# A change to a kernel

A Trainium2 kernel in raw Bass. Each change is traced through the code before it is run; then its result is given, and at the end why.

## The inputs

From the reference program:

~~~python
kernel_name = 'mk_adj_preln_d2_adj_64_abb032'
_drawn_inputs = setup_inputs
def setup_inputs(seed: int = 0):
    np.random.seed(seed)
    _w = jnp.asarray
    def _rec_inputs():
        import jax
        import jax.numpy as jnp
        _gk = jax.random.key(seed)
        x = -0.006082 + 1.001 * jax.random.normal(jax.random.fold_in(_gk, 1), (8192, 64), jnp.float32)
        _a = jax.random.bernoulli(jax.random.fold_in(_gk, 2), 0.000976562, (8192, 8192))
        _a = jnp.logical_or(_a, jnp.swapaxes(_a, -1, -2))
        _a = jnp.logical_or(_a, jnp.eye(8192, dtype=bool))
        adj = _a.astype(jnp.int32)
        return x, adj
    x, adj = _rec_inputs()
    def _L0_gnn_setup():
        import jax, jax.numpy as jnp
        import numpy as np
        ALPHA = 0.2
        NEG_INF = -9000000000000000.0
        key = jax.random.key(seed)
        k1, k2, k3, k4 = jax.random.split(key, 4)
        N, F_IN, F_OUT = (1024, 64, 64)
        h = jax.random.normal(k1, (N, F_IN), dtype=jnp.float32)
        adj = jax.random.randint(k2, (N, N), 0, 2, dtype=jnp.int32)
        lim_W = 1.414 * np.sqrt(6.0 / (F_IN + F_OUT))
        W = jax.random.uniform(k3, (F_IN, F_OUT), minval=-lim_W, maxval=lim_W, dtype=jnp.float32)
        lim_a = 1.414 * np.sqrt(6.0 / (2 * F_OUT + 1))
        a = jax.random.uniform(k4, (2 * F_OUT, 1), minval=-lim_a, maxval=lim_a, dtype=jnp.float32)
        return {'h': h, 'adj': adj, 'W': W, 'a': a}
    _L0_gnn_all = _L0_gnn_setup()
    _L0_gnn_in = {k: v for k, v in _L0_gnn_all.items() if k in ('W', 'a', )}
    del _L0_gnn_all
    def _L1_gnn_setup():
        import jax, jax.numpy as jnp
        import numpy as np
        N = 8192
        F_IN = 64
        F_OUT = 64
        ALPHA = 0.2
        NEG_INF = -9000000000000000.0
        key = jax.random.key(seed)
        k1, k2, k3, k4 = jax.random.split(key, 4)
        h = jax.random.normal(k1, (N, F_IN), dtype=jnp.float32)
        adj = jax.random.randint(k2, (N, N), 0, 2, dtype=jnp.int32)
        W = jax.random.normal(k3, (F_OUT, F_IN), dtype=jnp.float32) * (1.0 / np.sqrt(F_IN))
        a = jax.random.normal(k4, (2 * F_OUT,), dtype=jnp.float32) * (1.0 / np.sqrt(2 * F_OUT))
        return {'h': h, 'adj': adj, 'W': W, 'a': a}
    _L1_gnn_all = _L1_gnn_setup()
    _L1_gnn_in = {k: v for k, v in _L1_gnn_all.items() if k in ('W', 'a', )}
    del _L1_gnn_all
    return {
        "x": x,
        "adj": adj,
        "L0_gnn_W": _L0_gnn_in["W"],
        "L0_gnn_a": _L0_gnn_in["a"],
        "L1_gnn_W": _L1_gnn_in["W"],
        "L1_gnn_a": _L1_gnn_in["a"],
    }
def setup_inputs(seed=0):
    import zlib
    import numpy as np
    out = dict(_drawn_inputs(seed))
    spreads = {}
    factors = {}
    for name, (base, spread) in spreads.items():
        noise = np.random.default_rng([zlib.crc32(name.encode()), seed]).standard_normal(out[name].shape)
        drawn = base * np.exp(spread * noise) if base else spread * noise
        out[name] = jnp.asarray(drawn.astype(out[name].dtype))
    for name, factor in factors.items():
        out[name] = (out[name] * factor).astype(out[name].dtype)
    return out
~~~

## The kernel

This version passes the check below. Parts that the changes do not touch are left out, as marked.

~~~python
from contextlib import ExitStack
import numpy as np
import concourse.bass as bass
from concourse import mybir
ALU = mybir.AluOpType
ACT = mybir.ActivationFunctionType
AX = mybir.AxisListType
F32 = mybir.dt.float32
BF16 = mybir.dt.bfloat16
FP16 = mybir.dt.float16
FP8 = mybir.dt.float8e4
I32 = mybir.dt.int32
U16 = mybir.dt.uint16
U8 = mybir.dt.uint8
P = 128
LEAK = 0.2
EPS = 1e-5
BITS = 16
MARK = 0x40
MARKS = 0x4040
STEEP = 1e20
SPREAD = 12.0
TALL = 16.0
SEED = 2.0 ** -80
FAR = 1e30
def gat2_kernel(nc, x, adj, w0, a0, w1, a1, out):
    N, F = x.shape
    TILES = N // P
    GT = 4
    GROUP = GT * P
    GROUPS = N // GROUP
    GTS = (4, 8)
    LGROUPS = tuple(TILES // gt for gt in GTS)
    CTS = (8, 4)
    CHUNKS = tuple(TILES // ct for ct in CTS)
    UTS = (32, 16)
    UNPACKED = 2
    CPU = 4
    BLOCK = CTS[0] * GTS[0] * P
    LAYER = (0, LGROUPS[0] * CHUNKS[0])
    WPT = P // BITS
    LW = 1024
    LT = LW // P
    STEPS = N // LW
    GSTEPS = GT * STEPS
    PACE = GSTEPS // CHUNKS[0]
    AHEAD = 6 * PACE
    NAT = 8
    STAGES = 8
    OWN_BANKS = 2
    H = F + 1
    PARTS = 2
    PIECE = PARTS * H
    COLS = (0, PIECE, 2 * PIECE, 3 * PIECE)
    TOP = 2.0 ** 14
    QT = TILES // 4
    QB = QT // GT
    SB = 8
    SPLITS = TILES // SB
    TOG = 4
    EARLY = 3
    SPANS = (((0, 4),), ((0, EARLY), (EARLY, 4)))
    TURN = (0, 4)
    PROJ = (2, 6)
    ALL = 2 * GSTEPS
    FINISH = 6
# ... lines 67 to 69 left out
    def steps_at(c, limit):
        return [s for s in range(AHEAD + c * PACE, AHEAD + (c + 1) * PACE) if s < limit]
    def words_at(c, limit):
        done = [s + 1 for s in range(AHEAD + (c - 2) * PACE, AHEAD + (c - 1) * PACE) if (s + 1) % STEPS == 0]
        return [d // STEPS - 1 for d in done if d <= limit]
    def own_tiles(L, g, c):
        if L == 1:
            return int(c % 4 != 3 and not (isinstance(g, int) and g == 0 and c < 4))
        return int(c % 2 == 1 or (isinstance(g, int) and g >= GROUPS - 2))
# ... lines 79 to 91 left out
    def chunk(L, g, c):
        return g * CHUNKS[L] + (LAYER[L] + c)
    def where(L, r, e, side):
        if L == 0:
            return r, e
        q = 2 * r + e
        early = q < 3 * OWN_BANKS
        return q // 3 + (6 if early and side else 0), q % 3
    def last_in_bank(L, r, side):
        bank = where(L, r, 1, side)[0]
        return max(k for k in range(GTS[L]) if bank in (where(L, k, 0, side)[0], where(L, k, 1, side)[0]))
    with ExitStack() as ctx:
        def sb(name, shape, dt):
            return ctx.enter_context(nc.sbuf_tensor(name, shape, dt))
        def sem(name):
            return ctx.enter_context(nc.semaphore(name))
        x1 = nc.dram_tensor("x1_scratch", (N, F), F32)
        s_dram = nc.dram_tensor("s_scratch", (2, N), F32)
        d_dram = nc.dram_tensor("d_scratch", (2, N), F32)
        y_general = nc.dram_tensor("y_general", (2, N, F), F32)
        psum = ctx.enter_context(nc.psum_tensor("psum", [P, 8, 512], F32))
# ... lines 113 to 149 left out
        uv = sb("uv", [P, 2, TILES], F32)
# ... lines 151 to 163 left out
        def later(width):
            at[0] += width
            assert at[0] <= (STAGES + NAT) * LW // 2
            return stage_f[:, at[0] - width:at[0]]
# ... lines 168 to 172 left out
        sums_of = (sums0, sums1)
        total_of = (total0, total1)
        x_tiles = (x_tile0, x_tile1)
        y_tiles = (y_tile0, y_tile1)
        hneg_of = (hneg0, hneg1)
        th_of = (th0, th1)
        ex_of = (ex0, ex1)
        tmp_of = (tmp0, tmp1)
        rden_of = (rden0, rden1)
# ... lines 182 to 199 left out
        LC = 8
        vlow = toggle[:, :].bitcast(F32).rearrange("p (c j) -> p c j", j=LW)
        vhigh = work_f[:, TILES * F:2 * TILES * F].rearrange("p (c j) -> p c j", j=LW)
        scores = [vlow[:, c, :] if c < LC // 2 else vhigh[:, c - LC // 2, :] for c in range(LC)]
        nat = natural.rearrange("p s w -> p (s w)").bitcast(U8)
        adj_chunk = nat[:, 0:4 * LW].bitcast(I32)
        masked_d = nat[:, 0:4 * LW].bitcast(F32)
        d_row = nat[:, 4 * LW:8 * LW].bitcast(F32)
        leaked = d_row
# ... lines 209 to 211 left out
        chunk_max = small[:, 2 * P:2 * P + LC]
        chunk_sum = small[:, 2 * P + LC:2 * P + 2 * LC]
        col = [small[:, 3 * P + k:3 * P + k + 1] for k in range(6)]
        s_cur, row_max, row_leak, minus_max, row_sum, row_inv = col
# ... lines 216 to 256 left out
        chunk_used = sem("chunk_used")
        unpacked = sem("unpacked")
        anded = sem("anded")
        masks_ready = sem("masks_ready")
        bank_done = sem("bank_done")
        bank_free = sem("bank_free")
        sums_free = sem("sums_free")
        neg_ready = sem("neg_ready")
        tanh_ready = sem("tanh_ready")
        finish_step = sem("finish_step")
        y_ready = sem("y_ready")
        xt_in = sem("xt_in")
        y_stored = sem("y_stored")
        def pair(name):
            return [sem(f"{name}_{l}") for l in range(2)]
        unsafe_ready = sem("unsafe_ready")
        gen_d_turn = pair("gen_d_turn")
        gen_d_copied = pair("gen_d_copied")
        gen_d_stored = pair("gen_d_stored")
        gen_x_in = pair("gen_x_in")
        gen_in = pair("gen_in")
        gen_masked = pair("gen_masked")
        gen_scores = pair("gen_scores")
        gen_probs = pair("gen_probs")
        gen_turned = pair("gen_turned")
        gen_lhs = pair("gen_lhs")
        gen_mm = pair("gen_mm")
        gen_neg = pair("gen_neg")
        gen_tanh = pair("gen_tanh")
        gen_y = pair("gen_y")
        gen_y_stored = pair("gen_y_stored")
        gen_fixed = pair("gen_fixed")
        gen_step = pair("gen_step")
        def when_unsafe(eng, L, body):
            eng.wait_ge(unsafe_ready, L + 1)
            flag_value = eng.value_load(unsafe[0:1, L:L + 1], min_val=0, max_val=2)
            with eng.If(flag_value > 0):
                body()
        def settled(eng):
            eng.sem_inc(apart, 1)
        adj_t = adj.rearrange("(r p) (l w) -> r p l w", p=P, w=LW)
        block = ctx.enter_context(nc.Block())
        src_of = [x, x1[:, :]]
        dst_of = [x1[:, :], out]
        @block.sync
        def _(sp):
# ... lines 303 to 307 left out
            def load_x(L, q0, q1):
                src = src_of[L].rearrange("(t p) f -> p t f", p=P)
                for q in range(q0, q1):
                    sp.dma_start(xall[L][:, q * QT:(q + 1) * QT, :], src[:, q * QT:(q + 1) * QT, :]).then_inc(x_in[q], 16)
            def store_s(L):
                sp.wait_ge(s_copied, L + 1)
                sp.dma_start(s_dram[L].rearrange("(t p) -> t p", p=P), s_turned).then_inc(s_stored, 16)
                sp.wait_ge(s_stored, 16 * (L + 1))
            def move(L, g):
                gg = g + L * LGROUPS[0]
                gt = GTS[L]
                src = src_of[L].rearrange("(t p) f -> p t f", p=P)
                dst = dst_of[L].rearrange("(t p) f -> p t f", p=P)
                if not (isinstance(g, int) and gg == 0):
                    sp.wait_ge(finish_step, gg * FINISH)
                settled(sp)
                sp.dma_start(x_tiles[L][:, :, :], src[:, bass.ds(g * gt, gt), :]).then_inc(xt_in, 16)
                sp.wait_ge(y_ready, gg + 1)
                settled(sp)
                sp.dma_start(dst[:, bass.ds(g * gt, gt), :], y_tiles[L][:, :, :]).then_inc(y_stored, 16)
                sp.wait_ge(y_stored, (gg + 1) * 16)
                settled(sp)
            def load_row(L, g):
                gg = g + L * LGROUPS[0]
                rows = GTS[L] * P
                if not (isinstance(g, int) and g + L == 0):
                    sp.wait_ge(row_in, gg * 16)
                into = s_rows[L]
                sp.dma_start(into[:, g % 2, :] if isinstance(g, int) else into[:, bass.ds(g % 2, 1), :].rearrange("p o i -> p (o i)"),
                             s_dram[L:L + 1, bass.ds(g * rows, rows)].to_broadcast((P, rows))).then_inc(row_in, 16)
            def general(L):
                sp.wait_ge(gen_d_copied[L], 1)
                sp.dma_start(d_dram[L].rearrange("(t p) -> t p", p=P), d_turned).then_inc(gen_d_stored[L], 16)
                sp.wait_ge(gen_d_stored[L], 16)
                with sp.Fori(0, TILES) as r:
                    sp.dma_start(x_gen, src_of[L].rearrange("(t p) f -> t p f", p=P)[bass.ds(r, 1)]
                                 .rearrange("t p f -> (t p) f")).then_inc(gen_x_in[L], 16)
                    for c in range(LC):
                        sp.wait_ge(gen_masked[L], r * LC + (c + 1))
                        settled(sp)
                        sp.dma_start(adj_chunk, adj_t[bass.ds(r, 1), :, c, :].rearrange("r p w -> (r p) w")
                                     ).then_inc(gen_in[L], 16)
                        sp.dma_start(d_row, d_dram[L:L + 1, c * LW:(c + 1) * LW].to_broadcast((P, LW))
                                     ).then_inc(gen_in[L], 16)
                    sp.wait_ge(gen_y[L], r + 1)
                    settled(sp)
                    sp.dma_start(y_general[L].rearrange("(t p) f -> t p f", p=P)[bass.ds(r, 1)]
                                 .rearrange("t p f -> (t p) f"), y_gen).then_inc(gen_y_stored[L], 16)
                    sp.wait_ge(gen_y_stored[L], (r + 1) * 16)
                    settled(sp)
            def replace(L, q0, q1, nth):
                rows = slice(q0 * QT * P, q1 * QT * P)
                sp.dma_start(dst_of[L][rows, :], y_general[L][rows, :]).then_inc(gen_fixed[L], 16)
                sp.wait_ge(gen_fixed[L], 16 * nth)
            load_x(0, 0, 4)
# ... lines 363 to 368 left out
            with sp.Fori(2, GROUPS) as g:
                sp.wait_ge(masks_ready, (g - 1) * CHUNKS[0])
                settled(sp)
                load_row(0, g)
# ... lines 373 to 378 left out
            when_unsafe(sp, 0, lambda: replace(0, EARLY, 4, 2))
            load_x(1, EARLY, 4)
            store_s(1)
            when_unsafe(sp, 1, lambda: general(1))
            load_row(1, 0)
            load_row(1, 1)
            with sp.Fori(2, LGROUPS[1]) as g:
                sp.wait_ge(masks_ready, (g - 1) * CHUNKS[1] + LAYER[1])
                settled(sp)
                load_row(1, g)
                move(1, g - 2)
            move(1, LGROUPS[1] - 2)
            move(1, LGROUPS[1] - 1)
            when_unsafe(sp, 1, lambda: replace(1, 0, 4, 1))
        @block.scalar
        def _(act):
            act.sem_inc(stored, 2)
            act.sem_inc(bank_free, GT)
            def store_words(g, k):
                r = g * GT + k
                act.wait_ge(packed, (r + 1) * STEPS + NAT)
                settled(act)
                nc.scalar.copy(words[:, :, bass.ds(r * WPT, WPT)],
                               psum[:, 4 + k % 2, 0:TILES * WPT].rearrange("p (t w) -> p t w", t=TILES)
                               ).then_inc(stored, 1)
            def square_of(L, q):
                act.wait_ge(centred, 4 * L + q + 1)
                if L == 1 and q >= 2:
                    act.wait_ge(var_sums, 4 * L + q - 1)
                nc.scalar.activation(square[L][q], xall[L][:, q * QT:(q + 1) * QT, :], ACT.Square
                                     ).then_inc(squared, 1)
            def root(L, span):
                q0, q1 = SPANS[L][span]
                t = slice(q0 * QT, q1 * QT)
                act.wait_ge(var_ready, L + span + 1)
                nc.scalar.activation(std[:, t], var[:, t], ACT.Sqrt).then_inc(std_ready, 1)
            def rectify(L, b0, b1):
                for b in range(b0, b1):
                    act.wait_ge(turned, L * GROUPS + b + 1)
                    nc.scalar.activation(ht[:, b % 2, :], psum[:, TURN[L] + b % 2, 0:2 * P], ACT.Relu
                                         ).then_inc(ht_ready, 1)
                    if L == 0 and b % 8 == 7:
                        store_words(0, b // 8)
            def prepare(L):
                act.wait_ge(s_turn, L + 1)
                nc.scalar.copy(s_turned, psum[0:TILES, TURN[L], 0:P]).then_inc(s_copied, 1)
                act.wait_ge(exp_in, L + 1)
                nc.scalar.activation(dg[:, 0, :], sd[:, :, 1], ACT.Exp, bias=shift[:, 0:1])
                nc.scalar.activation(dg[:, 1, :], sd[:, :, 1], ACT.Exp, bias=shift[:, 1:2], scale=LEAK)
                nc.scalar.activation(uv[:, 0, :], zc[:, 2, :], ACT.Exp)
                nc.scalar.activation(uv[:, 1, :], zc[:, 3, :], ACT.Exp).then_inc(exp_ready, 1)
                when_unsafe(act, L, lambda: general(L))
                def round_off(i):
                    for k in range(2):
                        for e in range(2):
                            act.wait_ge(scaled[e], i * 2 + (L * SPLITS + k + 1))
                            settled(act)
                            nc.scalar.copy(parts[e][:, bass.ds((i * 2 + k) * SB, SB), 0, 0:F],
                                           rest[:, e, k, :, :]).then_inc(hi_ready[e], 1)
# ... lines 438 to 446 left out
            def general(L):
                act.wait_ge(gen_d_turn[L], 1)
                nc.scalar.copy(d_turned, psum[0:TILES, TURN[L] + 1, 0:P]).then_inc(gen_d_copied[L], 1)
                with act.Fori(0, TILES) as r:
                    for c in range(LC):
                        act.wait_ge(gen_scores[L], r * LC + (c + 1))
                        settled(act)
                        nc.scalar.activation(scores[c], scores[c], ACT.Exp, bias=minus_max).then_inc(gen_probs[L], 1)
                    for c in range(LC):
                        act.wait_ge(gen_turned[L], r * LC + (c + 1))
                        act.wait_ge(gen_mm[L], r * LC + (c + 1))
                        settled(act)
                        nc.scalar.copy(probs_t, psum[:, 0:2, :].rearrange("p b (t i) -> p (b t) i", i=P)
                                       ).then_inc(gen_lhs[L], 1)
                    act.wait_ge(gen_neg[L], r + 1)
                    settled(act)
                    nc.scalar.activation(th0[:, 0, :], hneg0[:, 0, :], ACT.Tanh, scale=0.5).then_inc(gen_tanh[L], 1)
                act.wait_ge(gen_y[L], TILES)
# ... lines 465 to 475 left out
            def take_sums(L, g, side):
                gt = GTS[L]
                act.wait_ge(sums_free, g + (L * LGROUPS[0] + 1))
                for r in range(gt):
                    last = last_in_bank(L, r, side)
                    if last < gt - 1:
                        act.wait_ge(bank_done, g * (gt - 1) + (L * LGROUPS[0] * (GTS[0] - 1) + last + 1))
                    else:
                        act.wait_ge(chunk_used, chunk(L, g, CHUNKS[L] - 1) + (TOG + 1))
                    settled(act)
                    for e in range(2):
                        bank, third = where(L, r, e, side)
                        ins = nc.scalar.activation(sums_of[L][:, r, PARTS * e:PARTS * (e + 1), :].rearrange("p k h -> p (k h)"),
                                                   psum[:, bank, COLS[third]:COLS[third + 1]], ACT.Copy,
                                                   scale=uv[:, e, bass.ds(g * GTS[L] + r, 1)])
                    ins.then_inc(bank_free, 1)
            def tanh(L, g):
                act.wait_ge(neg_ready, g + (L * LGROUPS[0] + 1))
                settled(act)
                nc.scalar.activation(th_of[L][:, :, :], hneg_of[L][:, :, :], ACT.Tanh, scale=0.5)
                nc.scalar.activation(ex_of[L][:, :, :], hneg_of[L][:, :, :], ACT.Exp).then_inc(tanh_ready, 1)
            def group(L, g, limit, first, side=0):
                act.wait_ge(row_in, (g + (L * LGROUPS[0] + 1)) * 16)
                for c in range(CHUNKS[L]):
                    signs(L, g, c)
                    if L == 0:
                        for k in words_at(c, limit):
                            store_words(g + 1, k)
                    if not first:
                        if L == 0 and c == 1:
                            take_sums(0, g - 1, 0)
                        if L == 0 and c == 5:
                            tanh(0, g - 1)
                        if L == 1 and c == 2:
                            take_sums(1, g - 1, 1 - side)
                        if L == 1 and c == 13:
                            tanh(1, g - 1)
# ... lines 513 to 528 left out
            root(1, 0)
            rectify(1, 0, (EARLY - 1) * QB)
            square_of(1, EARLY)
            rectify(1, (EARLY - 1) * QB, EARLY * QB)
            root(1, 1)
            rectify(1, EARLY * QB, GROUPS)
            prepare(1)
            group(1, 0, 0, True)
            with act.Fori(0, LGROUPS[1] // 2 - 1) as h:
                group(1, h * 2 + 1, 0, False, 1)
                group(1, h * 2 + 2, 0, False, 0)
            group(1, LGROUPS[1] - 1, 0, False, 1)
            take_sums(1, LGROUPS[1] - 1, 1)
            tanh(1, LGROUPS[1] - 1)
        @block.gpsimd
        def _(pool):
            nc.gpsimd.memset(ident[:, :], 0.0).then_inc(const_pool, 1)
            pool.wait_ge(const_pool, 1)
            nc.gpsimd.affine_select(out=ident[:, :], in_=ident[:, :], compare_op=ALU.not_equal, fill=1.0, base=0,
                                    pattern=[[-1, P]], channel_multiplier=1).then_inc(const_pool, 1)
            def load_adj(row_tile, first_step, steps=range(STEPS)):
                for s in steps:
                    slot = s % STAGES
                    pool.wait_ge(conv, first_step + (s + 1))
                    pool.dma_start(stage[:, slot, :], adj_t[bass.ds(row_tile, 1), :, s, :].rearrange("r p w -> (r p) w")
                                 ).then_inc(stage_in[slot], 16)
            def reduce_tops(L):
                pool.wait_ge(dmax_part, L + 1)
                nc.gpsimd.partition_all_reduce(top[:, :], tops[:, :], P,
                                               bass.bass_isa.ReduceOp.max).then_inc(dmax_ready, 1)
            pool.wait_ge(x_in[2], 16)
            for r in range(GT - 1):
                load_adj(r, r * STEPS)
            load_adj(GT - 1, (GT - 1) * STEPS, range(0, STEPS // 2))
            reduce_tops(0)
            load_adj(GT - 1, (GT - 1) * STEPS, range(STEPS // 2, STEPS))
            with pool.Fori(GT, TILES) as r:
                load_adj(r, r * STEPS)
            reduce_tops(1)
        @block.vector
        def _(dve):
# ... lines 570 to 575 left out
            def link(ins):
                links[0] += 1
                ins.then_inc(chain, 1)
                dve.wait_ge(chain, links[0])
# ... lines 580 to 602 left out
            def convert(eights, s):
                dve.wait_ge(stage_in[s % STAGES], (eights + (s // STAGES + 1)) * 16)
                dve.wait_ge(packed, eights * 8 + (s + 1))
                nc.vector.tensor_scalar(natural[:, s % NAT, :], stage[:, s % STAGES, :], 0.0, None,
                                        ALU.is_gt).then_inc(conv, 1)
            def centre(L, q):
                t = slice(q * QT, (q + 1) * QT)
                dve.wait_ge(x_in[q], 16 * (L + 1))
                link(nc.vector.tensor_reduce(mean[:, t], xall[L][:, t, :], AX.X, ALU.add))
                link(nc.vector.tensor_scalar(mean[:, t], mean[:, t], -1.0 / F, None, ALU.mult))
                nc.vector.tensor_tensor(xall[L][:, t, :], xall[L][:, t, :],
                                        mean[:, t].unsqueeze(2).to_broadcast((P, QT, F)),
                                        ALU.add).then_inc(centred, 1)
            def spread_of(L, q):
                t = slice(q * QT, (q + 1) * QT)
                dve.wait_ge(squared, 4 * L + q + 1)
                nc.vector.tensor_reduce(var[:, t], square[L][q], AX.X, ALU.add).then_inc(var_sums, 1)
            def variance(L, span):
                q0, q1 = SPANS[L][span]
                t = slice(q0 * QT, q1 * QT)
                dve.wait_ge(var_sums, 4 * L + q1)
                nc.vector.tensor_scalar(var[:, t], var[:, t], 1.0 / F, EPS, ALU.mult, ALU.add).then_inc(var_ready, 1)
            def invert_std(L, span):
                q0, q1 = SPANS[L][span]
                t = slice(q0 * QT, q1 * QT)
                dve.wait_ge(std_ready, L + span + 1)
                link(nc.vector.reciprocal(rstd[:, t], std[:, t]))
                link(nc.vector.tensor_tensor(newton[:, t], rstd[:, t], rstd[:, t], ALU.mult))
                link(nc.vector.tensor_tensor(newton[:, t], newton[:, t], var[:, t], ALU.mult))
                link(nc.vector.tensor_scalar(newton[:, t], newton[:, t], -0.5, 1.5, ALU.mult, ALU.add))
                link(nc.vector.tensor_tensor(rstd[:, t], rstd[:, t], newton[:, t], ALU.mult))
# ... lines 634 to 710 left out
            def plant(L, n):
                if n == 0:
                    dve.wait_ge(whmean_mm, L + 1)
                    nc.vector.tensor_reduce(seed[:, 0:F], psum[:, PROJ[L] + 1, 0:8 * F].rearrange("p (t f) -> p f t", t=8),
                                            AX.X, ALU.add).then_inc(seed_step, 1)
                else:
                    dve.wait_ge(seed_step, L * 8 + n)
                if n == 1:
                    nc.vector.tensor_scalar(seed[:, 0:F], seed[:, 0:F], SEED / N, None, ALU.mult).then_inc(seed_step, 1)
                if n in (2, 4, 6):
                    nc.vector.tensor_copy(seed_part[:, :], seed[:, :]).then_inc(seed_step, 1)
                if n == 3:
                    nc.vector.tensor_scalar(seed_sum[:, :], seed_part[:, :], ident[:, 0:1], None, ALU.mult)
                if n in (5, 7):
                    ins = nc.vector.scalar_tensor_tensor(seed_sum[:, :], seed_part[:, :], ident[:, n // 2 - 1:n // 2],
                                                         seed_sum[:, :], ALU.mult, ALU.add)
                    if n == 7:
                        ins.then_inc(seed_step, 1)
                if n in (3, 5):
                    nc.vector.tensor_tensor(seed[:, :], seed[:, :], seed_part[:, :], ALU.subtract).then_inc(seed_step, 1)
                if n == 8:
                    for k in range(3):
                        ins = nc.vector.tensor_copy(seed_w[:, COLS[k]:COLS[k] + H], seed_sum[:, :])
                    ins.then_inc(seed_ready, 1)
                    nc.vector.memset(seed[:, F:H], SEED)
            GEN_STEPS = 5 * LC + 6 + 3 * LC + 3 + 7
            def general(L):
                dve.sem_inc(gen_masked[L], 1)
                with dve.Fori(0, TILES) as r:
                    done = [0]
                    def link(ins):
                        done[0] += 1
                        ins.then_inc(gen_step[L], 1)
                        dve.wait_ge(gen_step[L], r * GEN_STEPS + done[0])
                    for c in range(LC):
                        dve.wait_ge(gen_in[L], r * (LC * 32) + (c + 1) * 32)
                        link(nc.vector.tensor_scalar(scores[c], adj_chunk, 0, None, ALU.is_gt))
                        link(nc.vector.tensor_tensor(masked_d, scores[c], d_row, ALU.mult))
                        link(nc.vector.tensor_scalar(scores[c], scores[c], FAR, -FAR, ALU.mult, ALU.add))
                        link(nc.vector.tensor_tensor(scores[c], scores[c], masked_d, ALU.add))
                        dve.sem_inc(gen_masked[L], 1)
                        link(nc.vector.tensor_reduce(chunk_max[:, c:c + 1], scores[c], AX.X, ALU.max))
                    link(nc.vector.tensor_copy(s_cur, sd[:, bass.ds(r, 1), 0]))
                    link(nc.vector.tensor_reduce(row_max, chunk_max, AX.X, ALU.max))
                    link(nc.vector.tensor_tensor(row_max, row_max, s_cur, ALU.add))
                    link(nc.vector.tensor_scalar(row_leak, row_max, LEAK, None, ALU.mult))
                    link(nc.vector.tensor_tensor(row_max, row_max, row_leak, ALU.max))
                    link(nc.vector.tensor_scalar(minus_max, row_max, -1.0, None, ALU.mult))
                    for c in range(LC):
                        link(nc.vector.tensor_scalar(scores[c], scores[c], s_cur, None, ALU.add))
                        link(nc.vector.tensor_scalar(leaked, scores[c], LEAK, None, ALU.mult))
                        link(nc.vector.tensor_tensor(scores[c], scores[c], leaked, ALU.max))
                        dve.sem_inc(gen_scores[L], 1)
                    for c in range(LC):
                        dve.wait_ge(gen_probs[L], r * LC + (c + 1))
                        ins = nc.vector.tensor_reduce(chunk_sum[:, c:c + 1], scores[c], AX.X, ALU.add)
                    link(ins)
                    link(nc.vector.tensor_reduce(row_sum, chunk_sum, AX.X, ALU.add))
                    link(nc.vector.reciprocal(row_inv, row_sum))
                    dve.wait_ge(gen_mm[L], (r + 1) * LC + 1)
                    link(nc.vector.tensor_scalar(y_gen, psum[:, 2, 0:F], row_inv, None, ALU.mult))
                    nc.vector.tensor_scalar(hneg0[:, 0, :], y_gen, 0.0, None, ALU.min).then_inc(gen_neg[L], 1)
                    dve.wait_ge(gen_tanh[L], r + 1)
                    link(nc.vector.tensor_scalar(hneg0[:, 0, :], th0[:, 0, :], -0.5, 0.5, ALU.mult, ALU.add))
                    link(nc.vector.reciprocal(hneg0[:, 0, :], hneg0[:, 0, :]))
                    link(nc.vector.tensor_tensor(hneg0[:, 0, :], hneg0[:, 0, :], th0[:, 0, :], ALU.mult))
                    link(nc.vector.tensor_scalar(y_gen, y_gen, 0.0, None, ALU.max))
                    link(nc.vector.tensor_tensor(y_gen, y_gen, hneg0[:, 0, :], ALU.add))
                    dve.wait_ge(gen_x_in[L], (r + 1) * 16)
                    link(nc.vector.tensor_tensor(y_gen, y_gen, x_gen, ALU.add))
                    dve.sem_inc(gen_y[L], 1)
                    assert done[0] == GEN_STEPS, done[0]
            def unpack(L, g, u):
                n = chunk(L, g, (u - 1) * CPU)
                if not (isinstance(g, int) and n <= 0):
                    dve.wait_ge(chunk_used, n + TOG)
                gt, ut = GTS[L], UTS[L]
                half = CPU * BLOCK
# ... lines 789 to 798 left out
            def own_signs(L, g, c):
                dve.wait_ge(chunk_used, chunk(L, g, c) + 1)
                dve.wait_ge(row_in, (g + (L * LGROUPS[0] + 1)) * 16)
                row = (s_rows[L][:, g % 2, :] if isinstance(g, int)
                       else s_rows[L][:, bass.ds(g % 2, 1), :].rearrange("p o i -> p (o i)"))
# ... lines 804 to 808 left out
            def masks(L, g, c, between):
# ... lines 810 to 819 left out
                if c % CPU == 0:
                    dve.wait_ge(unpacked, g * (CHUNKS[L] // CPU) + ((LAYER[L] + c) // CPU + 1))
                nc.vector.tensor_tensor(pos, edge, pos, ALU.bitwise_and).then_inc(anded, 1)
                between(1)
# ... lines 824 to 827 left out
                between(2)
            def finish(L, g, step):
                gg = g + L * LGROUPS[0]
                gt = GTS[L]
                before = gg * FINISH
                parts4, sum1, inv, h, hn = sums_of[L], total_of[L], rden_of[L], tmp_of[L], hneg_of[L]
                if step == 0:
                    dve.wait_ge(bank_free, g * gt + (L * TILES + gt + GT))
                    nc.vector.tensor_tensor(parts4[:, :, 0:2, :], parts4[:, :, 0:2, :], parts4[:, :, 2:4, :],
                                            ALU.add).then_inc(finish_step, 1)
                if step == 1:
                    dve.wait_ge(finish_step, before + 1)
                    nc.vector.tensor_tensor(sum1[:, :, :], parts4[:, :, 0, :], parts4[:, :, 1, :],
                                            ALU.add).then_inc(finish_step, 1)
                if step == 2:
                    dve.wait_ge(finish_step, before + 2)
                    dve.sem_inc(sums_free, 1)
                    nc.vector.reciprocal(inv[:, :, :], sum1[:, :, F:H]).then_inc(finish_step, 1)
                if step == 3:
                    dve.wait_ge(finish_step, before + 3)
                    nc.vector.tensor_tensor(h[:, :, :], sum1[:, :, 0:F], inv[:, :, :].to_broadcast((P, gt, F)),
                                            ALU.mult).then_inc(finish_step, 1)
                if step == 4:
                    dve.wait_ge(finish_step, before + 4)
                    nc.vector.tensor_scalar(hn[:, :, :], h[:, :, :], 0.0, None, ALU.min).then_inc(neg_ready, 1)
                if step == 5:
                    dve.wait_ge(tanh_ready, gg + 1)
                    nc.vector.scalar_tensor_tensor(hn[:, :, :], ex_of[L][:, :, :], 1.0, th_of[L][:, :, :], ALU.add,
                                                   ALU.mult).then_inc(finish_step, 1)
                if step == 6:
                    dve.wait_ge(xt_in, (gg + 1) * 16)
                    nc.vector.scalar_tensor_tensor(h[:, :, :], h[:, :, :], 0.0, x_tiles[L][:, :, :], ALU.max,
                                                   ALU.add).then_inc(finish_step, 1)
                if step == 7:
                    dve.wait_ge(finish_step, before + FINISH)
                    if not (isinstance(g, int) and gg == 0):
                        dve.wait_ge(y_stored, gg * 16)
                    nc.vector.tensor_tensor(y_tiles[L][:, :, :], hn[:, :, :], h[:, :, :], ALU.add).then_inc(y_ready, 1)
            def finish_between(L, g, c, k):
                if L == 0:
                    if c == 3:
                        finish(0, g, k)
                    if c == 4 and k < 2:
                        finish(0, g, 3 + k)
                    if c == 6 and k > 0:
                        finish(0, g, 4 + k)
                    if c == 7 and k == 0:
                        finish(0, g, 7)
                elif k == 1:
                    if 5 <= c < 10:
                        finish(1, g, c - 5)
                    if c == 11:
                        finish(1, g, 6)
                    if c == 14:
                        finish(1, g, 5)
                    if c == 15:
                        finish(1, g, 7)
            def group(L, g, limit, first):
                if L == 0:
                    dve.wait_ge(stored, g * GT + (GT + 2))
                for c in range(CHUNKS[L]):
                    if c % CPU == 0:
                        unpack(L, g, c // CPU)
                    def between(k):
                        if L == 0:
                            for s in steps_at(c, limit)[(0, 1, 2)[k]:(1, 2, PACE)[k]]:
                                convert((g + 1) * (GSTEPS // 8), s)
                        if not first:
                            finish_between(L, g - 1, c, k)
                    masks(L, g, c, between)
# ... lines 898 to 929 left out
            for i in range(EARLY - 1):
                take_wh(1, i)
            centre(1, EARLY)
            take_wh(1, EARLY - 1)
            spread_of(1, EARLY)
            variance(1, 1)
            invert_std(1, 1)
            take_wh(1, EARLY)
            prepare(1)
            group(1, 0, 0, True)
            with dve.Fori(1, LGROUPS[1]) as g:
                group(1, g, 0, False)
            for step in (0, 1, 2, 3, 4, 6, 5, 7):
                finish(1, LGROUPS[1] - 1, step)
        @block.tensor
        def _(pe):
            pe.sem_inc(packed, NAT)
            pe.sem_inc(chunk_used, TOG)
            def constants():
                pe.wait_ge(const_in, 96)
                pe.wait_ge(const_pool, 2)
                for l in range(2):
                    ins = nc.tensor.transpose(psum[0:F, 0, l * F:(l + 1) * F], wrow[:, l, :], ident[0:F, 0:F])
                ins.then_inc(const_pe, 1)
                pe.wait_ge(const_dve, 3)
                nc.tensor.matmul(psum[0:F, 1, 0:2], wcol[:, 0, :], acol[:, 0, :], start=True, stop=True)
# ... lines 956 to 959 left out
            def pack(g, s):
                step = g * GSTEPS + s
                k = s // STEPS
                pe.wait_ge(conv, step + (STAGES + 1))
                if s % STEPS == 0:
                    pe.wait_ge(stored, g * GT + k + 1)
# ... lines 966 to 973 left out
                def turn(b):
                    if b % QB == 0:
                        pe.wait_ge(centred, 4 * L + b // QB + 1)
                    for j in range(GT // 2):
                        t = b * GT + 2 * j
                        ins = nc.tensor.transpose(psum[:, TURN[L] + b % 2, j * P:(j + 1) * P],
                                                  xall[L][:, t:t + 2, :].rearrange("p t f -> p (t f)"), ident[:, :])
                    ins.then_inc(turned, 1)
                def project(b):
                    pe.wait_ge(ht_ready, L * GROUPS + b + 1)
                    pe.wait_ge(wh_free, L * GROUPS + b + 1)
                    for j in range(GT // 2):
                        ins = nc.tensor.matmul(psum[:, PROJ[L] + b % 2, j * 2 * (F + 2):(j + 1) * 2 * (F + 2)],
                                               ht[:, b % 2, j * P:(j + 1) * P],
                                               waug[:, L, :, :].rearrange("p k f -> p (k f)"),
                                               start=True, stop=True)
                    ins.then_inc(wh_mm, 1)
# ... lines 991 to 1018 left out
            def general(L):
                nc.tensor.transpose(psum[0:TILES, TURN[L] + 1, 0:P], sd[:, :, 1], ident[:, :]).then_inc(gen_d_turn[L], 1)
                pe.sem_inc(gen_mm[L], 1)
                with pe.Fori(0, TILES) as r:
                    for c in range(LC):
                        pe.wait_ge(gen_probs[L], r * LC + (c + 1))
                        settled(pe)
                        for k in range(LT):
                            ins = nc.tensor.transpose(psum[:, k // 4, (k % 4) * P:(k % 4 + 1) * P],
                                                      scores[c][:, k * P:(k + 1) * P], ident[:, :])
                        ins.then_inc(gen_turned[L], 1)
                        pe.wait_ge(gen_lhs[L], r * LC + (c + 1))
                        settled(pe)
                        for k in range(LT):
                            t = c * LT + k
                            ins = nc.tensor.matmul(psum[:, 2, 0:F], probs_t[:, k, :], wh[:, t, :],
                                                   start=t == 0, stop=t == TILES - 1)
                        ins.then_inc(gen_mm[L], 1)
# ... lines 1037 to 1050 left out
            def group(L, g, limit, side=0):
                for c in range(CHUNKS[L]):
                    n = chunk(L, g, c)
                    if L == 0:
                        for s in steps_at(c, limit)[:2]:
                            pack(g + 1, s)
                    pe.wait_ge(masks_ready, n + 1)
                    settled(pe)
                    for r in range(GTS[L]):
                        if c == 0:
                            seed_bank(L, g, r, side)
                        for j in range(CTS[L]):
                            t = c * CTS[L] + j
                            for e, mask in ((0, tog[L][:, c % TOG, j, r * P:(r + 1) * P]),
                                            (1, bits[L][:, (c // CPU) % UNPACKED, (c % CPU) * CTS[L] + j, r * P:(r + 1) * P])):
                                bank, third = where(L, r, e, side)
                                ins = nc.tensor.matmul(psum[:, bank, COLS[third]:COLS[third + 1]], mask.bitcast(FP8),
                                                       parts[e][:, t, :, :].rearrange("p k h -> p (k h)"),
                                                       start=False, stop=(c == CHUNKS[L] - 1 and j == CTS[L] - 1),
                                                       skip_group_check=True)
                        if c == CHUNKS[L] - 1 and r < GTS[L] - 1:
                            ins.then_inc(bank_done, 1)
                    ins.then_inc(chunk_used, 1)
                    if L == 0:
                        for s in steps_at(c, limit)[2:]:
                            pack(g + 1, s)
# ... lines 1077 to 1093 left out
_INS = ["x", "adj", "L0_gnn_W", "L0_gnn_a", "L1_gnn_W", "L1_gnn_a"]
def kernel(**inputs):
# ... lines 1096 to 1100 left out
    for name in _INS:
        a = np.ascontiguousarray(inputs[name])
        arrays[f"in_{name}_dram"] = a
        args.append(nc.dram_tensor(f"in_{name}_dram", a.shape, _mybir.dt.from_np(a.dtype), kind="ExternalInput").ap())
    args.append(nc.dram_tensor("out_dram", inputs["x"].shape, _mybir.dt.float32, kind="ExternalOutput").ap())
# ... lines 1106 to 1109 left out
~~~

## The check

Each version is built for the chip and then run in the instruction-level simulator with its race detector on. The run must end, and the outputs must be finite and agree with the reference within bounds. A version can fail by a data race, a semaphore race, a deadlock, NaN or inf, wrong values, a read of memory that it has not written, or a refusal by the build. The simulator fills memory that was never written with NaN and refuses most reads of bytes that still belong to an earlier tile.

## Change 1, to the kernel above

~~~diff
--- before.py
+++ after.py
@@ -267,6 +267,12 @@
         y_ready = sem("y_ready")
         xt_in = sem("xt_in")
         y_stored = sem("y_stored")
+        tail_act = sem("tail_act")
+        tail_dve = sem("tail_dve")
+        tail_step = sem("tail_step")
+        tail_neg = sem("tail_neg")
+        tail_tanh = sem("tail_tanh")
+        tail_y = sem("tail_y")
         def pair(name):
             return [sem(f"{name}_{l}") for l in range(2)]
         unsafe_ready = sem("unsafe_ready")
@@ -287,6 +293,14 @@
         gen_y_stored = pair("gen_y_stored")
         gen_fixed = pair("gen_fixed")
         gen_step = pair("gen_step")
+        LAST = LGROUPS[1] - 1
+        TAIL = GTS[1] // 2
+        def tail_row_done(eng, r):
+            last = last_in_bank(1, r, 1)
+            if last < GTS[1] - 1:
+                eng.wait_ge(bank_done, LAST * (GTS[1] - 1) + (LGROUPS[0] * (GTS[0] - 1) + last + 1))
+            else:
+                eng.wait_ge(chunk_used, chunk(1, LAST, CHUNKS[1] - 1) + (TOG + 1))
         def when_unsafe(eng, L, body):
             eng.wait_ge(unsafe_ready, L + 1)
             flag_value = eng.value_load(unsafe[0:1, L:L + 1], min_val=0, max_val=2)
@@ -388,7 +402,15 @@
                 load_row(1, g)
                 move(1, g - 2)
             move(1, LGROUPS[1] - 2)
-            move(1, LGROUPS[1] - 1)
+            sp.wait_ge(finish_step, (LGROUPS[0] + LAST) * FINISH)
+            sp.dma_start(x_tiles[1][:, :, :], src_of[1].rearrange("(t p) f -> p t f", p=P)[:, LAST * GTS[1]:TILES, :]
+                         ).then_inc(xt_in, 16)
+            for h in range(2):
+                t0 = LAST * GTS[1] + h * TAIL
+                sp.wait_ge(tail_y, h + 1)
+                sp.dma_start(dst_of[1].rearrange("(t p) f -> p t f", p=P)[:, t0:t0 + TAIL, :],
+                             y_tiles[1][:, h * TAIL:(h + 1) * TAIL, :]).then_inc(y_stored, 16)
+            sp.wait_ge(y_stored, (LGROUPS[0] + LAST + 2) * 16)
             when_unsafe(sp, 1, lambda: replace(1, 0, 4, 1))
         @block.scalar
         def _(act):
@@ -538,8 +560,18 @@
                 group(1, h * 2 + 1, 0, False, 1)
                 group(1, h * 2 + 2, 0, False, 0)
             group(1, LGROUPS[1] - 1, 0, False, 1)
-            take_sums(1, LGROUPS[1] - 1, 1)
-            tanh(1, LGROUPS[1] - 1)
+            act.wait_ge(sums_free, LAST + (LGROUPS[0] + 1))
+            for r in range(GTS[1]):
+                tail_row_done(act, r)
+                bank, third = where(1, r, 0, 1)
+                nc.scalar.activation(sums_of[1][:, r, 0:PARTS, :].rearrange("p k h -> p (k h)"),
+                                     psum[:, bank, COLS[third]:COLS[third + 1]], ACT.Copy,
+                                     scale=uv[:, 0, LAST * GTS[1] + r:LAST * GTS[1] + r + 1]).then_inc(tail_act, 1)
+            for h in range(2):
+                rows = slice(h * TAIL, (h + 1) * TAIL)
+                act.wait_ge(tail_neg, h + 1)
+                nc.scalar.activation(th_of[1][:, rows, :], hneg_of[1][:, rows, :], ACT.Tanh, scale=0.5)
+                nc.scalar.activation(ex_of[1][:, rows, :], hneg_of[1][:, rows, :], ACT.Exp).then_inc(tail_tanh, 1)
         @block.gpsimd
         def _(pool):
             nc.gpsimd.memset(ident[:, :], 0.0).then_inc(const_pool, 1)
@@ -733,38 +765,50 @@
                         ins = nc.vector.tensor_copy(seed_w[:, COLS[k]:COLS[k] + H], seed_sum[:, :])
                     ins.then_inc(seed_ready, 1)
                     nc.vector.memset(seed[:, F:H], SEED)
-            GEN_STEPS = 5 * LC + 6 + 3 * LC + 3 + 7
+            GEN_STEPS = 5 * LC + 6 + 3 * LC + LC + 2 + 7
+            HALF = LC // 2
             def general(L):
                 dve.sem_inc(gen_masked[L], 1)
                 with dve.Fori(0, TILES) as r:
                     done = [0]
-                    def link(ins):
+                    def link(ins, rolled=0):
                         done[0] += 1
                         ins.then_inc(gen_step[L], 1)
-                        dve.wait_ge(gen_step[L], r * GEN_STEPS + done[0])
-                    for c in range(LC):
-                        dve.wait_ge(gen_in[L], r * (LC * 32) + (c + 1) * 32)
-                        link(nc.vector.tensor_scalar(scores[c], adj_chunk, 0, None, ALU.is_gt))
-                        link(nc.vector.tensor_tensor(masked_d, scores[c], d_row, ALU.mult))
-                        link(nc.vector.tensor_scalar(scores[c], scores[c], FAR, -FAR, ALU.mult, ALU.add))
-                        link(nc.vector.tensor_tensor(scores[c], scores[c], masked_d, ALU.add))
-                        dve.sem_inc(gen_masked[L], 1)
-                        link(nc.vector.tensor_reduce(chunk_max[:, c:c + 1], scores[c], AX.X, ALU.max))
+                        dve.wait_ge(gen_step[L], rolled + (r * GEN_STEPS + done[0]))
+                    def quarter_of(region, c):
+                        return region[:, bass.ds(c, 1), :].rearrange("p o j -> p (o j)")
+                    for half, region in enumerate((vlow, vhigh)):
+                        with dve.Fori(0, HALF) as c:
+                            score = quarter_of(region, c)
+                            dve.wait_ge(gen_in[L], r * (LC * 32) + (c * 32 + (half * HALF + 1) * 32))
+                            link(nc.vector.tensor_scalar(score, adj_chunk, 0, None, ALU.is_gt), c * 5)
+                            link(nc.vector.tensor_tensor(masked_d, score, d_row, ALU.mult), c * 5)
+                            link(nc.vector.tensor_scalar(score, score, FAR, -FAR, ALU.mult, ALU.add), c * 5)
+                            link(nc.vector.tensor_tensor(score, score, masked_d, ALU.add), c * 5)
+                            dve.sem_inc(gen_masked[L], 1)
+                            link(nc.vector.tensor_reduce(chunk_max[:, bass.ds(c + half * HALF, 1)], score, AX.X, ALU.max),
+                                 c * 5)
+                        done[0] += 5 * (HALF - 1)
                     link(nc.vector.tensor_copy(s_cur, sd[:, bass.ds(r, 1), 0]))
                     link(nc.vector.tensor_reduce(row_max, chunk_max, AX.X, ALU.max))
                     link(nc.vector.tensor_tensor(row_max, row_max, s_cur, ALU.add))
                     link(nc.vector.tensor_scalar(row_leak, row_max, LEAK, None, ALU.mult))
                     link(nc.vector.tensor_tensor(row_max, row_max, row_leak, ALU.max))
                     link(nc.vector.tensor_scalar(minus_max, row_max, -1.0, None, ALU.mult))
-                    for c in range(LC):
-                        link(nc.vector.tensor_scalar(scores[c], scores[c], s_cur, None, ALU.add))
-                        link(nc.vector.tensor_scalar(leaked, scores[c], LEAK, None, ALU.mult))
-                        link(nc.vector.tensor_tensor(scores[c], scores[c], leaked, ALU.max))
-                        dve.sem_inc(gen_scores[L], 1)
-                    for c in range(LC):
-                        dve.wait_ge(gen_probs[L], r * LC + (c + 1))
-                        ins = nc.vector.tensor_reduce(chunk_sum[:, c:c + 1], scores[c], AX.X, ALU.add)
-                    link(ins)
+                    for half, region in enumerate((vlow, vhigh)):
+                        with dve.Fori(0, HALF) as c:
+                            score = quarter_of(region, c)
+                            link(nc.vector.tensor_scalar(score, score, s_cur, None, ALU.add), c * 3)
+                            link(nc.vector.tensor_scalar(leaked, score, LEAK, None, ALU.mult), c * 3)
+                            link(nc.vector.tensor_tensor(score, score, leaked, ALU.max), c * 3)
+                            dve.sem_inc(gen_scores[L], 1)
+                        done[0] += 3 * (HALF - 1)
+                    for half, region in enumerate((vlow, vhigh)):
+                        with dve.Fori(0, HALF) as c:
+                            dve.wait_ge(gen_probs[L], r * LC + (c + half * HALF + 1))
+                            link(nc.vector.tensor_reduce(chunk_sum[:, bass.ds(c + half * HALF, 1)], quarter_of(region, c),
+                                                         AX.X, ALU.add), c)
+                        done[0] += HALF - 1
                     link(nc.vector.tensor_reduce(row_sum, chunk_sum, AX.X, ALU.add))
                     link(nc.vector.reciprocal(row_inv, row_sum))
                     dve.wait_ge(gen_mm[L], (r + 1) * LC + 1)
@@ -863,6 +907,51 @@
                     if not (isinstance(g, int) and gg == 0):
                         dve.wait_ge(y_stored, gg * 16)
                     nc.vector.tensor_tensor(y_tiles[L][:, :, :], hn[:, :, :], h[:, :, :], ALU.add).then_inc(y_ready, 1)
+            tail_order = []
+            def tail_rows(h):
+                for r in range(h * TAIL, (h + 1) * TAIL):
+                    tail_row_done(dve, r)
+                    bank, third = where(1, r, 1, 1)
+                    nc.vector.tensor_scalar(sums_of[1][:, r, PARTS:2 * PARTS, :].rearrange("p k h -> p (k h)"),
+                                            psum[:, bank, COLS[third]:COLS[third + 1]],
+                                            uv[:, 1, LAST * GTS[1] + r:LAST * GTS[1] + r + 1], None, ALU.mult
+                                            ).then_inc(tail_dve, 1)
+            def tail(h, step):
+                rows = slice(h * TAIL, (h + 1) * TAIL)
+                parts4, sum1, inv, ht1, hn = (sums_of[1][:, rows], total_of[1][:, rows], rden_of[1][:, rows], tmp_of[1][:, rows],
+                                              hneg_of[1][:, rows])
+                def counts(ins):
+                    tail_order.append((h, step))
+                    ins.then_inc(tail_step, 1)
+                def wait_step(k):
+                    dve.wait_ge(tail_step, tail_order.index((h, k)) + 1)
+                if step == 0:
+                    dve.wait_ge(tail_act, (h + 1) * TAIL)
+                    dve.wait_ge(tail_dve, (h + 1) * TAIL)
+                    counts(nc.vector.tensor_tensor(parts4[:, :, 0:2, :], parts4[:, :, 0:2, :], parts4[:, :, 2:4, :], ALU.add))
+                if step == 1:
+                    wait_step(0)
+                    counts(nc.vector.tensor_tensor(sum1, parts4[:, :, 0, :], parts4[:, :, 1, :], ALU.add))
+                if step == 2:
+                    wait_step(1)
+                    counts(nc.vector.reciprocal(inv, sum1[:, :, F:H]))
+                if step == 3:
+                    wait_step(2)
+                    counts(nc.vector.tensor_tensor(ht1, sum1[:, :, 0:F], inv.to_broadcast((P, TAIL, F)), ALU.mult))
+                if step == 4:
+                    wait_step(3)
+                    nc.vector.tensor_scalar(hn, ht1, 0.0, None, ALU.min).then_inc(tail_neg, 1)
+                if step == 5:
+                    dve.wait_ge(xt_in, (LGROUPS[0] + LGROUPS[1]) * 16)
+                    counts(nc.vector.scalar_tensor_tensor(ht1, ht1, 0.0, x_tiles[1][:, rows, :], ALU.max, ALU.add))
+                if step == 6:
+                    dve.wait_ge(tail_tanh, h + 1)
+                    counts(nc.vector.scalar_tensor_tensor(hn, ex_of[1][:, rows, :], 1.0, th_of[1][:, rows, :], ALU.add,
+                                                          ALU.mult))
+                if step == 7:
+                    wait_step(6)
+                    dve.wait_ge(y_stored, (LGROUPS[0] + LAST) * 16)
+                    nc.vector.tensor_tensor(y_tiles[1][:, rows, :], hn, ht1, ALU.add).then_inc(tail_y, 1)
             def finish_between(L, g, c, k):
                 if L == 0:
                     if c == 3:
@@ -939,8 +1028,19 @@
             group(1, 0, 0, True)
             with dve.Fori(1, LGROUPS[1]) as g:
                 group(1, g, 0, False)
-            for step in (0, 1, 2, 3, 4, 6, 5, 7):
-                finish(1, LGROUPS[1] - 1, step)
+            dve.wait_ge(sums_free, LAST + (LGROUPS[0] + 1))
+            tail_rows(0)
+            for step in range(2):
+                tail(0, step)
+            tail_rows(1)
+            for step in range(2, 5):
+                tail(0, step)
+                tail(1, step - 2)
+            for step in range(5, 8):
+                tail(1, step - 2)
+                tail(0, step)
+            for step in range(6, 8):
+                tail(1, step)
         @block.tensor
         def _(pe):
             pe.sem_inc(packed, NAT)
~~~

### Trace

1. The hunks, in order.
- Six new semaphores `tail_act`, `tail_dve`, `tail_step`, `tail_neg`, `tail_tanh`, `tail_y`.
- `LAST` = 7, `TAIL` = 4, and `tail_row_done`, which waits on `bank_done` or `chunk_used`.
- Sync: the last `move` becomes one load of `x_tiles[1]` and two half stores of `y_tiles[1]`, on `xt_in`, `tail_y`, `y_stored`.
- Scalar: the last `take_sums` copies only e = 0 from PSUM into `sums1`; `tanh` runs in two halves.
- Vector `general`: three chunk loops become `Fori(0, 4)` over `vlow` and `vhigh`; `GEN_STEPS` is recounted.
- Vector `tail_rows` reads e = 1 from PSUM into `sums1`; `tail` is `finish` on four rows.
- Vector: the last `finish` calls are replaced by an interleaving of the two halves.

2. Numbers. TILES = 64, LGROUPS = (16, 8), CHUNKS = (8, 16), LAYER[1] = 128. With L = 1 and side 1, `where` gives q = 2r + e, bank q // 3, plus 6 when q < 6.
- r0: e0 bank 6, e1 bank 6. r1: e0 bank 6, e1 bank 7. r2: 7, 7.
- r3: 2, 2. r4: e0 bank 2, e1 bank 3. r5: 3, 3. r6: 4, 4. r7: e0 bank 4, e1 bank 5.
- `last_in_bank` by the e = 1 bank: 1, 2, 2, 4, 5, 5, 7, 7.

3. Are the PSUM reads ordered after TensorE? For r0 the wait is `bank_done` ≥ 49 + 48 + 2 = 99. Layer 0 gives 16 × 3 = 48 and groups 0 to 6 give 49, so 99 is row 1 of the last group, the last writer of bank 6. For r4, row 5 (103) is awaited, which covers bank 2 (last writer row 4) and bank 3. For r6 and r7 the wait is `chunk_used` ≥ 112 + 128 + 15 + 5 = 260, which is 4 plus all 256 chunks. The Trainium skill, "TensorE: Matmul & The Clock Gate", states that matmuls end in program order, so each count covers the earlier rows. Both readers are behind the writer.

4. Are the two readers ordered against each other? Before the change ScalarE alone read both parts. Now ScalarE reads `where(1, r, 0, 1)` and VectorE reads `where(1, r, 1, 1)`.
- r0: ScalarE reads bank 6 columns 0:130, VectorE bank 6 columns 130:260, all 128 partitions. The ScalarE read waits on `sums_free` ≥ 24 and `bank_done` ≥ 99. The VectorE read waits on the same two. Both are released by one increment.
- r2: both read bank 7 after `bank_done` ≥ 100. r3: both read bank 2 after 102.
- r5: both read bank 3. r6: both read bank 4 after `chunk_used` ≥ 260.
- The only edge from ScalarE to VectorE is `dve.wait_ge(tail_act, (h + 1) * TAIL)` in step 0, which comes after `tail_rows(h)`. For h = 1, `tail_act` ≥ 4 was seen, covering ScalarE rows 0 to 3 only; rows 4 to 7 remain unordered with `tail_rows(1)`. ScalarE never waits on `tail_dve`; its first wait on VectorE is `tail_neg`, after all eight copies.
The Trainium skill, "PSUM — Partial Sum Buffer", states that any two engines on one bank and quadrant at once collide, a read against a read included and at disjoint columns too, and that the guard must be by bank. Nothing printed separates these pairs, so this is a bank conflict between ScalarE and VectorE, first at bank 6.

5. `sums1` writes. ScalarE writes `0:PARTS`, VectorE `PARTS:2 * PARTS`: disjoint. The earlier readers are `finish` steps 0 and 1 of group 6; `sums_free` is raised in step 2 after `finish_step` ≥ before + 2. That is 23 increments by then, plus an initial one in lines left out, which the passing wait `g + 16 + 1` = 24 at g = 7 requires. Step 0 waits on both `tail_act` and `tail_dve` before reading. Closed by those two waits. The pointer scalar `uv[:, 1, 56 + r]` is fp32 SBUF written in `prepare(1)`; the VectorE wait on `exp_ready` lies in lines left out. One PSUM tensor input and an SBUF output are legal.

6. Order of the tail steps. Issue order: (0,0), (0,1), rows(1), (0,2), (1,0), (0,3), (1,1), (0,4), (1,2), (1,3), (0,5), (1,4), (0,6), (1,5), (0,7), (1,6), (1,7). Counted steps give `tail_step` values 1 (0,0), 2 (0,1), 3 (0,2), 4 (1,0), 5 (0,3), 6 (1,1), 7 (1,2), 8 (1,3), 9 (0,5), 10 (0,6), 11 (1,5), 12 (1,6). Every `wait_step` names an entry already in `tail_order`.
- (0,5) reads `ht1` from (0,3): the wait ≥ 5 in (0,4) precedes it. It overwrites `ht1` that (0,4) reads; two VectorE instructions lie between, and (1,3) waits ≥ 7 for (1,2), which was issued after (0,4).
- (0,7) waits ≥ 10, and (1,7) waits ≥ 12: both inputs covered, all increments from one engine.
- (0,6) overwrites `hn` after `tail_tanh` ≥ 1, raised by the Exp that read it.
- (1,5) overwrites what (1,4) read with (0,6) between and no semaphore. The Trainium skill, "VectorE: DVE Perf Modes", measures read-after-write hazards only and does not say for this order; it stays a lesser doubt.

7. DMA counts. `xt_in`: 23 loads by `move`, the new one makes 24 × 16 = 384, the value awaited. It is issued after `finish_step` ≥ 23 × 6 = 138, the end of group 6's counted steps, which include the read of `x_tiles[1]`. `y_stored`: 368 after `move(1, 6)`; VectorE waits for 368 before writing `y_tiles[1]`. Two stores bring 400 = (16 + 7 + 2) × 16, the full count. Could a tail store meet VectorE's 368 wait? The first store needs `tail_y` ≥ 1, raised after that wait, and Sync had itself seen 368. Tiles 56:60 and 60:64 complete the output. No cycle: `tail_neg` follows `tail_act`, `tail_tanh` follows `tail_neg`.

8. `general`. `GEN_STEPS` = 40 + 6 + 24 + 8 + 2 + 7 = 87. Traced: half 0 adds 5 + 15, half 1 the same (40), then 6, then 2 × (3 + 9) = 24, then 2 × (1 + 3) = 8, then 2 + 7: 87, so the assert holds. Half 1, c = 0 waits 21 to 25; c = 3 ends at 25 + 15 = 40. `gen_in` at half 1, c = 3 is r × 256 + 96 + 160 = r × 256 + 256, as before. The body runs only when `unsafe` is positive, set in lines left out. It now nests two register loops inside an `If` with dynamic slices; on the register budget for this the Trainium skill does not say.

9. Weighing. Counts, waits and values close in steps 3, 5, 7 and 8. The missing order of step 4 exists on every schedule, and the shared release makes the two reads of bank 6 start together. The same-engine overwrite of step 6 and the nested loops of step 8 are only possible faults. The run is expected to stop on a PSUM bank conflict between the ScalarE copy and the VectorE `tensor_scalar` of the last group.

Verdict before the run: it fails with a data race (chance of passing: 25 in 100).

### Result

The version failed with a data race.

~~~text
PsumBankConflict: PSUM bank conflict (core 0): Activation READ(psum) and the earlier DVE READ(psum) both use PSUM bank 6, partitions 0-31, and nothing orders them: the earlier instruction is DVE instruction #2200 and engine Activation is only synchronized with DVE instructions through #2199.
Prior Instruction I-5096 : DVE TensorScalarPtr wait:S[bank_done]>=99 out=[dt.float32@stream_set+2178:[[8192, 128], [1, 130]]] in=[dt.float32@psum_set+3202:[[4096, 128], [1, 130]], dt.float32@uv_set+120:[[128, 128], [1, 1]]] op0=AluOpType.mult reverse0=False op1=AluOpType.bypass reverse1=False apply_transpose=False is_tensor_scalar_addr=False is_scalar_tensor_tensor=False is_tensor_tensor_scan=False negate_second_output=False  update:S[tail_dve]++1
Current Instruction I-2262 : ACT Activation wait:S[bank_done]>=99 out=[dt.float32@stream_set+2048:[[8192, 128], [1, 130]]] in=[dt.float32@psum_set+3072:[[4096, 128], [1, 130]], 0, dt.float32@uv_set+56:[[128, 128], [1, 1]], 0] func=ActivationFunctionType.Copy  update:S[tail_act]++1
~~~

## Trying a fix

Step 4 found this fault: the VectorE `TensorScalarPtr` at column 130 and the ScalarE copy at column 0 are row 0's two reads of bank 6, both behind `bank_done` ≥ 99. Per bank, `tail_rows` must wait on `tail_act` for ScalarE's last copy, through row `last_in_bank(1, r, 1)`.

~~~diff
--- before.py
+++ after.py
@@ -912,4 +912,5 @@
                 for r in range(h * TAIL, (h + 1) * TAIL):
                     tail_row_done(dve, r)
+                    dve.wait_ge(tail_act, last_in_bank(1, r, 1) + 1)
                     bank, third = where(1, r, 1, 1)
                     nc.vector.tensor_scalar(sums_of[1][:, r, PARTS:2 * PARTS, :].rearrange("p k h -> p (k h)"),
~~~

The waits become 2, 3, 3, 5, 6, 6, 8, 8, so each bank's VectorE reads follow all its ScalarE reads, in banks 6, 7, 2, 3 and 4 alike. ScalarE raises `tail_act` eight times before it waits on `tail_neg`, so no cycle arises, and no later ScalarE copy enters a bank already read by VectorE. The counts and space stay unchanged. A hidden fault in the half stores or the step overlap remains the smaller risk. Chance of passing: 88 in 100.

The patched version passed the check.

The run confirms that ordering the two readers bank by bank closes the conflict; the patched version was not run on a chip. It cures the fault and keeps the split and the two halves. It gives up the overlap of the engines within banks 6, 7, 2, 3 and 4. "`tail_rows` must wait on `tail_act`" is too strong: ScalarE waiting on `tail_dve` for a shared bank could also order the reads.

## Why change 1 failed

Both readers stood behind the matmul, which orders each after TensorE but not against the other. The rule comes from the Trainium skill, "PSUM — Partial Sum Buffer", and the message agrees with it: two engines must not touch one bank and quadrant at once, even read against read at disjoint columns. Before the change, `take_sums` read both parts on ScalarE alone, so the two reads were one engine's, not two engines'. A run on a chip could go wrong too, since that page measured status 1004 and wrong data for colliding readers (this kernel was not run there).

The trace in hindsight. Step 4 decided it, on the bank table of step 2. Two of its phrases are false. "The only edge from ScalarE to VectorE" omits the later `tail_tanh`. "Its first wait on VectorE is `tail_neg`" omits the earlier `sums_free`. Neither orders the reads.

Step 5 rested on left-out lines (the initial `sums_free`, the `exp_ready` wait), and step 8 on `unsafe`. The build accepted the nested loops. The patched version leaves the overwrite of `ht1` at (1,5) as it was and passed, so the checker allows it; that settles nothing for the chip.

To carry over. When a PSUM evacuation is split between ScalarE and VectorE, list the bank of every read on each engine. The two engines' reads of a shared bank and quadrant need an order between them, by one semaphore or a chain of them, because a common wait on the matmul does not order the two readers. The same holds where one of the two accesses is a write.
